# A change to a kernel

A Trainium2 kernel in raw Bass. Each change is traced through the code before it is run; then its result is given, and at the end why.

## The inputs

From the reference program:

~~~python
kernel_name = 'mk_gnn_resnorm_d4_gnn_r64_f66bf6'
~~~

The reference program's inputs, by name, type and shape:

~~~text
x: float32 [100000, 64]
src: int32 [25000]
dst: int32 [25000]
edge_attr_3: float32 [25000, 3]
L0_gnn_Wd1: float32 [3, 64]
L0_gnn_bd1: float32 [64]
L0_gnn_g1: float32 [64]
L0_gnn_b1: float32 [64]
L0_gnn_Wd2: float32 [64, 64]
L0_gnn_bd2: float32 [64]
L0_gnn_g2: float32 [64]
L0_gnn_b2: float32 [64]
L0_gnn_W1: float32 [64, 64]
L0_gnn_W2: float32 [64, 64]
L0_gnn_W3: float32 [64, 64]
L1_gnn_W_l: float32 [64, 64]
L1_gnn_W_r: float32 [64, 64]
L1_gnn_b: float32 [64]
L1_gnn_gamma: float32 [64]
L1_gnn_beta: float32 [64]
L2_gnn_W: float32 [1, 128]
L2_gnn_b: float32 [1]
L3_gnn_W1: float32 [128, 64]
L3_gnn_b1: float32 [128]
L3_gnn_W2: float32 [128, 128]
L3_gnn_b2: float32 [128]
L3_gnn_W3: float32 [64, 128]
L3_gnn_b3: float32 [64]
~~~

## The kernel

This version passes the check below. Parts that the changes do not touch are left out, as marked.

~~~python
import math
import concourse.bass as bass
from concourse import mybir
from contextlib import ExitStack
F32 = mybir.dt.float32
I32 = mybir.dt.int32
BF16 = mybir.dt.bfloat16
F16 = mybir.dt.float16
U8 = mybir.dt.uint8
ALU = mybir.AluOpType
ACT = mybir.ActivationFunctionType
AX = mybir.AxisListType.X
N = 100000
E = 25000
C = 64
H = 128
P = 128
CT = 4
CE = CT * P
ITERS = -(-E // (2 * CE))
EP = ITERS * 2 * CE
NT = EP // P
ST = 10
NODE_ROWS = 8
DN = P * NODE_ROWS
D_FULL = N // DN
D_REST = (N - D_FULL * DN) // NODE_ROWS
D_ITERS = D_FULL // 2
BLOCKS_G1, BLOCKS_OU = 21, 47
# ... lines 30 to 35 stand in the diff
EPS = 1e-5
BIG = 1e30
GELU = "gelu_and_others"
LN_EXP = "natural_log_exp_and_others"
class Plan:
    def __init__(self, nc, ctx):
        self.nc, self.ctx = nc, ctx
    def sb(self, name, shape, dt=F32):
        return self.ctx.enter_context(self.nc.sbuf_tensor(name, shape, dt))
    def dram(self, name, shape, dt=F32):
        return self.nc.dram_tensor(name, shape, dt, kind="Internal").ap()
class Stage:
# ... lines 48 to 53 left out
    def sb(self, name, shape, dt=F32):
        return self.ctx.enter_context(self.nc.sbuf_tensor(f"{self.name}_{name}", shape, dt))
    def ps(self, name, shape, dt=F32):
        return self.ctx.enter_context(self.nc.psum_tensor(f"{self.name}_{name}", shape, dt))
    def sem(self, name):
        s = self.nc.alloc_semaphore(f"{self.name}_{name}")
        self.sems.append(s)
        return s
    def pair(self, name):
        return [self.sem(f"{name}0"), self.sem(f"{name}1")]
# ... lines 64 to 69 left out
def groups(ap, n):
    return ap.rearrange("p (n f) -> p n f", n=n)
def over(ap, f):
    return ap.unsqueeze(2).to_broadcast([ap.shape[0], ap.shape[1], f])
def row(ap, n):
    return ap.rearrange("(a n) -> a n", a=1)
def build(nc, a, out):
    ctx = ExitStack()
    with ctx:
        k = Plan(nc, ctx)
        k.ident = k.sb("ident", [P, P])
        k.ones = k.sb("ones", [P, H])
        k.same = k.sb("same", [P, EP + 4], U8)
        k.last = k.sb("last", [P, NT])
        k.src = k.sb("src", [P, NT], I32)
        k.dst = k.sb("dst", [P, NT], I32)
# ... lines 86 to 94 left out
        k.center = k.sb("center", [P, P])
# ... lines 96 to 116 left out
        k.gram = k.sb("gram", [P, P + 1])
# ... lines 118 to 121 left out
        k.t1 = k.dram("t1", (2 * EP, C)); k.d1 = k.t1
# ... lines 123 to 143 left out
def by_chunk(ap):
    return ap.rearrange("(i t p) f -> i p t f", t=CT, p=P)
def one(ap, i):
    v = ap[bass.ds(i, 1)]
    return v.rearrange("a p t f -> (a p) t f")
def index_stage(nc, k, a):
    Q = NT // 2
    with Stage(nc, "ix") as g:
        ends = g.sb("ends", [Q, 6, 2 * P], I32)
# ... lines 153 to 171 left out
        zeros = g.sem("zeros"); made = g.sem("made")
        dstp = a["dstp"]
        with nc.Block() as block:
# ... lines 175 to 224 left out
            def _(pool):
                gp = nc.gpsimd
# ... lines 227 to 274 left out
            def _(dve):
# ... lines 276 to 281 left out
                v.tensor_copy(endf[:, 2, :], ends[:, 2, :]).then_inc(esteps, 1)
# ... lines 283 to 289 left out
                for n, dst in enumerate((k.dst, k.put, k.src, k.last)):
                    v.tensor_copy(dst[:, :].rearrange("p (q h) -> p h q", h=2), pT[n // 2][:, n % 2, :, :])\
                        .then_inc(tables, 1)
                v.tensor_copy(endf[:, 4, :], ends[:, 4, :])
                v.tensor_tensor(fore[:, :], ends[:, 4, :], ends[:, 5, :], ALU.not_equal)
# ... lines 295 to 317 left out
                for n in range(2):
                    i = v.tensor_copy(crow[:, n, 0:Q], pr[n][:, :])
                i.then_inc(dsteps, 1)
                dve.wait_ge(dsteps, 2)
                v.tensor_tensor_scan(crow[:, 2, 1:Q + 1], crow[:, 1, 0:Q], crow[:, 0, 0:Q], 0.0, ALU.mult, ALU.add)\
# ... lines 323 to 364 left out
                v.memset(k.center[:, :], 0.0)
                v.memset(k.halves[:, :], 0.0).then_inc(made, 1)
                dve.wait_ge(made, 1)
                for h in range(2):
                    v.memset(k.halves[C * h:C * h + C, h:h + 1], 1.0)
                    v.tensor_scalar(k.center[C * h:C * h + C, C * h:C * h + C],
                                    k.ident[C * h:C * h + C, C * h:C * h + C], -1.0 / C, None, ALU.add)
def reuse(eng, sem, value):
    if not (isinstance(value, int) and value == 0):
        eng.wait_ge(sem, value)
def last_of(j, b):
    return 2 * j + (b + 1)
# ... lines 377 to 395 stand in the diff
        pool.sem_inc(self.passed, 1)
        for t in range(CT):
            for h in range(2):
# ... lines 399 to 406 stand in the diff
    with Stage(nc, "mg") as g:
        pair = lambda name, shape, dt=F32: [g.sb(f"{name}{b}", shape, dt) for b in range(2)]
        attr = g.sb("attr", [P, QUARTER * CE])
        turned_w = g.sb("turned_w", [C, 100])
        inner, mean4 = g.sb("inner", [100, 100]), g.sb("mean4", [100, 100])
# ... lines 412 to 428 left out
        names = ("wide_blank", "wide_in", "ones_in", "attr_in", "blank", "summed_w", "centered_w", "w_turned", "w_flat", "w_inner", "blocks",
                 "inner_in", "product", "prod", "var", "clamped", "ln", "rstd", "scaled0",
                 "first", "gelu1", "second", "added", "sq", "sumsq", "var_ln", "dev", "scaled", "turned", "gelu2",
                 "numbered", "ranks_in", "sides", "values", "equal", "ranked", "own_f", "found_in", "place_in",
                 "same_in", "zero_in", "pos_in")
        e = {n: g.sem(n) for n in names}
        y_in = [g.sem(f"y_in{n}") for n in range(4)]
        with nc.Block() as block:
            @block.gpsimd
            def _(pool):
                gp = nc.gpsimd
                gp.iota(rank_i[:, :], pattern=[[0, 1]], base=1, channel_multiplier=1).then_inc(e["numbered"], 1)
# ... lines 441 to 450 stand in the diff
                    if u >= 4:
                        sp.wait_ge(e["equal"], u - 3)
                    sp.dma_start(y[u % 4][:, :], row(k.wanted[u * CE:(u + 1) * CE], CE).to_broadcast([P, CE]))\
                        .then_inc(y_in[u % 4], 16)
                sp.wait_ge(e["ones_in"], 1)
# ... lines 456 to 469 left out
            def _(pe):
                t = nc.tensor
                def first(j, hf):
                    m = 2 * j + hf
                    reuse(pe, e["gelu1"], max(0, m - 1))
                    for b in range(2):
                        h, at = divmod(2 * j + b, QUARTER)
                        i = t.matmul(pt[hf][C * b:C * b + C, 0:HALF], wide[:, h, :],
                                     attr[0:100, at * CE + hf * HALF:at * CE + hf * HALF + HALF], start=True, stop=True)
                    i.then_inc(e["first"], 1)
                def second(j, hf):
                    m = 2 * j + hf
                    pe.wait_ge(e["gelu1"], m + 1)
                    reuse(pe, e["added"], max(0, m - 1))
# ... lines 484 to 486 left out
                    i.then_inc(e["second"], 1)
# ... lines 488 to 495 left out
                def ranks(u):
                    pe.wait_ge(e["equal"], u + 1)
                    for n in range(CT):
                        cols = slice(n * P, n * P + P)
                        at = u * CT + n
                        t.matmul(prn[:, at, 0:1], E_[u % 2][:, cols], rank[:, :], start=False, stop=False,
                                 skip_group_check=True)
                        for h in range(2):
                            i = t.matmul(prn[:, at, 1:2], sg[u % 3][h][:, cols], one16[:, :], start=False, stop=False,
# ... lines 505 to 606 left out
            def _(dve):
                v = nc.vector
                def center_weights():
                    parts = [(k.wd1[32 * n:32 * n + 4, :], 32 * n, 4) for n in range(4)] + \
                        [(k.wd2[C * h:C * h + C, C * h:C * h + C], C * h, C) for h in range(2)]
                    for w, first, rows in parts:
                        at = rowsum[first:first + rows, 0:1] if rows == 4 else rowsum[first:first + rows, 1:2]
# ... lines 614 to 617 left out
                    for w, first, rows in parts:
                        at = rowsum[first:first + rows, 0:1] if rows == 4 else rowsum[first:first + rows, 1:2]
# ... lines 620 to 631 left out
                def sums(j):
                    for hf in range(2):
                        m = 2 * j + hf
                        dve.wait_ge(e["sq"], m + 1)
                        v.tensor_reduce(out=q[:, m * CT:(m + 1) * CT], in_=groups(zq[hf][:, :], CT), op=ALU.add,
                                        axis=AX).then_inc(e["sumsq"], 1)
# ... lines 638 to 652 left out
                for n in range(4):
                    at = slice(32 * n, 32 * n + 4)
                    v.memset(mean4[at, at], 1.0 / C).then_inc(e["inner_in"], 1)
                dve.wait_ge(e["w_inner"], 1)
                for n in range(4):
                    at = slice(32 * n, 32 * n + 4)
                    v.tensor_copy(inner[at, at], pz[1][at, at]).then_inc(e["inner_in"], 1)
                dve.wait_ge(e["attr_in"], 64)
                for c in range(QUARTER + 2):
# ... lines 662 to 666 left out
                    if c >= 2:
                        at = attr[0:100, (c - 2) * CE:(c - 1) * CE]
# ... lines 669 to 708 left out
class NodeLane:
    def __init__(self, nc, g, k, x, first, count):
        self.nc, self.k, self.x, self.first, self.count = nc, k, x, first, count
        F = NODE_ROWS * C
        self.X = [[g.sb(f"nx{w}{b}", [P, F]) for b in range(2)] for w in range(2)]
        self.Z = [g.sb(f"nz{b}", [P, NODE_ROWS // 2 * (P + 1)]) for b in range(2)]
        self.Q = [g.sb(f"nq{b}", [P, F]) for b in range(2)]
        self.ZT = [g.sb(f"nzt{b}", [P, F]) for b in range(2)]
        self.st = [g.sb(f"nst{b}", [P, 3, NODE_ROWS]) for b in range(2)]
# ... lines 718 to 752 left out
    def dve_center(self, dve, i, w):
        v, d, G = self.nc.vector, self.d, NODE_ROWS
        for b in range(2):
            p = self.parts(i, b)
            dve.wait_ge(self.x_in[w][b], 8 * i + (8 if w else 16))
            v.tensor_reduce(out=self.st[b][0:p, 0, :], in_=groups(self.X[w][b][0:p, :], G), op=ALU.add, axis=AX)\
                .then_inc(d["sum"], 1)
        for b in range(2):
            p = self.parts(i, b)
            dve.wait_ge(d["sum"], last_of(i, b))
            v.scalar_tensor_tensor(groups(self.X[w][b][0:p, :], G), over(self.st[b][0:p, 0, :], C), -1.0 / C,
                                   groups(self.X[w][b][0:p, :], G), ALU.mult, ALU.add).then_inc(d["cen"], 1)
    def act_square(self, act, i, w):
        d = self.d
        for b in range(2):
            p = self.parts(i, b)
            act.wait_ge(d["cen"], last_of(i, b))
            reuse(act, d["sumsq"], 2 * i)
            self.nc.scalar.activation(self.Q[b][0:p, :], self.X[w][b][0:p, :], ACT.Square).then_inc(d["sq"], 1)
    def dve_sumsq(self, dve, i):
        d = self.d
        for b in range(2):
            p = self.parts(i, b)
            dve.wait_ge(d["sq"], last_of(i, b))
            self.nc.vector.tensor_reduce(out=self.st[b][0:p, 1, :], in_=groups(self.Q[b][0:p, :], NODE_ROWS),
                                         op=ALU.add, axis=AX).then_inc(d["sumsq"], 1)
    def act_dev(self, act, i):
        s, d = self.nc.scalar, self.d
        for b in range(2):
            p = self.parts(i, b)
            act.wait_ge(d["sumsq"], last_of(i, b))
            s.activation(self.st[b][0:p, 1, :], self.st[b][0:p, 1, :], ACT.Ln, scale=1.0 / C, bias=self.k.eps[0:p, 0:1])\
                .then_inc(d["ln"], 1)
        for b in range(2):
            p = self.parts(i, b)
            act.wait_ge(d["ln"], last_of(i, b))
            s.activation(self.st[b][0:p, 2, :], self.st[b][0:p, 1, :], ACT.Exp, scale=-0.5).then_inc(d["dev"], 1)
    def dve_norm(self, dve, i, w):
        d = self.d
        for b in range(2):
            p = self.parts(i, b)
            dve.wait_ge(d["dev"], last_of(i, b))
            if not isinstance(i, int) or i >= 1:
                dve.wait_ge(d["gram"], last_of(i, b) - 2)
                dve.wait_ge(self.x1_out[b], 16 * i)
            self.nc.vector.tensor_tensor(
# ... lines 799 to 801 left out
                .to_broadcast([p, NODE_ROWS // 2, 2, C]), ALU.mult).then_inc(d["norm"], 1)
    def pe_turn(self, pe, i, b):
        d, p = self.d, self.parts(i, b)
        pe.wait_ge(d["norm"], last_of(i, b))
        if p == P:
            reuse(pe, d["flat"], 2 * i + b)
            for n in range(NODE_ROWS // 2):
                s = self.nc.tensor.transpose(self.pXT[:, n * P:n * P + P], self.Z[b][:, n * (P + 1):n * (P + 1) + P],
                                             self.k.ident[:, :])
            s.then_inc(d["turned"], 1)
    def pe_gram(self, pe, i, b, pG):
        p = self.parts(i, b)
        for n in range(NODE_ROWS // 2):
            rows = self.Z[b][0:p, n * (P + 1):(n + 1) * (P + 1)]
            s = self.nc.tensor.matmul(pG, rows[:, 0:P], rows, start=False, stop=False, skip_group_check=True)
        s.then_inc(self.d["gram"], 1)
    def act_flat(self, act, i, b):
        d = self.d
        if self.parts(i, b) == P:
            act.wait_ge(d["turned"], last_of(i, b))
            if not isinstance(i, int) or i >= 1:
                act.wait_ge(self.turned_out[b], 16 * i)
            self.nc.scalar.activation(self.ZT[b][:, :], self.pXT[:, :], ACT.Copy).then_inc(d["flat"], 1)
def attention_stage(nc, k, a):
    with Stage(nc, "at") as g:
        pairs = lambda name, shape, dt=F32: [g.sb(f"{name}{b}", shape, dt) for b in range(2)]
        both = lambda name, shape, dt=F32: [pairs(f"{name}{w}", shape, dt) for w in range(2)]
        early = k.early
        W, got = early.W, early.got
        twice = g.sb("twice", [P, P])
        upper = g.sb("upper", [P, P])
        XF = pairs("XF", [P, CE])
        anew = pairs("anew", [P, CE])
        L = pairs("L", [P, CE])
        M = pairs("M", [P, CE + 1])
        A = pairs("A", [P, CE])
        S = pairs("S", [P, CE])
        Y = both("Y", [P, 2 * CT * C])
        N1 = pairs("N1", [P, 2 * CT * C])
        Q = pairs("Q", [P, 2 * CT * C])
# ... lines 842 to 848 stand in the diff
        zero = g.sb("zero", [1, 2 * (P + 1)])
        pA = [g.ps(f"pA{b}", [P, CE]) for b in range(2)]
        pL = [g.ps(f"pL{b}", [P, CE]) for b in range(2)]
        pV = [g.ps(f"pV{b}", [P, CE]) for b in range(2)]
        pG = g.ps("pG", [P, 2, P + 1])
# ... lines 854 to 863 stand in the diff
            @block.gpsimd
            def _(pool):
# ... lines 866 to 884 stand in the diff
                def edges(q, r):
# ... lines 886 to 892 stand in the diff
                            sp.dma_start(one(by_chunk(k.d1), 2 * r + b), groups(Z[b][:, :], CT)).then_inc(d1_out[b], 16)
                def step(q, r, w, more=True):
                    if q is not None and more:
                        lane.sp_load(sp, q + 1, 1 - w)
                    if r is not None:
# ... lines 898 to 905 left out
                with sp.Fori(0, ITERS // 2 - 2) as j:
# ... lines 907 to 911 left out
                for b in range(2):
                    sp.wait_ge(s1_out[b], 16 * ITERS)
# ... lines 914 to 916 left out
            def _(pe):
                t = nc.tensor
                def step(q, r, w):
                    if q is not None:
                        for b in range(2):
                            pe.wait_ge(got[w][b], seen(q, w, 32 * CT))
# ... lines 923 to 929 stand in the diff
                        for b in range(2):
                            pe.wait_ge(e["ends"], last_of(q, b))
# ... lines 932 to 937 stand in the diff
                        for b in range(2):
                            t.matmul(pL[b][:, :], twice[rows[b], :], z[rows[b], :], start=False, stop=True,
                                     skip_group_check=True)
                        for b in range(2):
                            t.matmul(pV[b][:, :], upper[rows[b], :], z[rows[b], :], start=False, stop=True,
                                     skip_group_check=True).then_inc(e["products"], 1)
# ... lines 944 to 958 stand in the diff
                            i.then_inc(e["gram"], 1)
                        lane.pe_turn(pe, r, 1)
                        lane.pe_gram(pe, r, 1, pG[:, 1, :])
                pe.wait_ge(e["starts"], 10)
                pe.wait_ge(ones_z, 2)
# ... lines 964 to 968 left out
            def _(act):
                s = nc.scalar
                s.preload_act_table_set(LN_EXP)
                def step(q, r, w):
                    first = [] if q is None else range(2)
                    second = [] if r is None else range(2)
                    for b in first:
                        act.wait_ge(e["turned"], last_of(q, b))
                        s.activation(XF[b][:, :], pA[b][:, :], ACT.Copy).then_inc(e["ends"], 1)
                    for b in first:
                        reuse(act, e["maxed"], 2 * q)
# ... lines 980 to 988 stand in the diff
                        act.wait_ge(e["sumsq"], last_of(q, b))
                        s.activation(st[b][:, 1, :], st[b][:, 1, :], ACT.Ln, scale=1.0 / C, bias=k.eps[:, 0:1])\
                            .then_inc(e["ln"], 1)
                    for b in first:
                        act.wait_ge(e["ln"], last_of(q, b))
                        s.activation(st[b][:, 2, :], st[b][:, 1, :], ACT.Exp, scale=-0.5).then_inc(e["dev"], 1)
                    for b in second:
                        act.wait_ge(e["back"], last_of(r, b))
                        reuse(act, e["ratio"], 2 * r)
                        s.activation(groups(D[b][:, :], CT), ends(pA[b])[:, :, 0, :], ACT.Ln).then_inc(e["lnsum"], 1)
                    for b in second:
# ... lines 1000 to 1005 left out
                    for b in first:
                        act.wait_ge(e["diffs"], last_of(q, b))
                        s.activation(L[b][:, :], A[b][:, :], ACT.Relu).then_inc(e["bent"], 1)
                        s.activation(A[b][:, :], A[b][:, :], ACT.Relu, scale=-1.0).then_inc(e["bent"], 1)
                    for b in second:
                        act.wait_ge(e["zcen"], last_of(r, b))
                        reuse(act, e["zsumsq"], 2 * r)
                        s.activation(R[b][:, :], Z[b][:, :], ACT.Square).then_inc(e["zsq"], 1)
                    for b in first:
                        act.wait_ge(e["bent"], 4 * q + (2 * b + 2))
                        s.activation(A[b][:, :], A[b][:, :], ACT.Exp, scale=-1.0).then_inc(e["decay"], 1)
                    for b in second:
# ... lines 1018 to 1020 left out
                    for b in second:
                        act.wait_ge(e["zln"], last_of(r, b))
                        s.activation(zt[b][:, 2, :], zt[b][:, 1, :], ACT.Exp, scale=-0.5).then_inc(e["zdev"], 1)
                    for b in first:
                        s.activation(L[b][:, :], L[b][:, :], ACT.Exp, scale=-1.0).then_inc(e["weights"], 1)
# ... lines 1026 to 1029 left out
            def _(dve):
# ... lines 1031 to 1046 left out
                def step(q, r, w):
                    first = [] if q is None else range(2)
                    second = [] if r is None else range(2)
                    for b in second:
                        dve.wait_ge(e["weights"], last_of(r, b))
                        v.tensor_tensor(L[b][high, :], L[b][high, :], pV[b][high, :], ALU.mult)\
                            .then_inc(e["weighed"], 1)
                    for b in second:
                        dve.wait_ge(e["weighed"], last_of(r, b))
# ... lines 1056 to 1076 stand in the diff
                            .then_inc(e["sumsq"], 1)
                    if r is not None:
                        lane.dve_norm(dve, r, 1 - w)
                    for b in first:
                        dve.wait_ge(e["products"], last_of(q, b))
                        v.tensor_copy(M[b][:, 0:1], M[1 - b][:, CE:CE + 1])
                        dve.wait_ge(e["anew"], last_of(q, b))
                        v.tensor_tensor_scan(M[b][:, 1:CE + 1], pL[b][:, :], anew[b][:, :], M[1 - b][:, CE:CE + 1],
                                             ALU.max, ALU.add).then_inc(e["maxed"], 1)
                        dve.wait_ge(e["maxed"], last_of(q, b))
                    for b in first:
                        v.tensor_tensor(A[b][:, :], M[b][:, 0:CE], pL[b][:, :], ALU.subtract)\
                            .then_inc(e["diffs"], 1)
                    if q is not None:
                        lane.dve_sumsq(dve, q)
                    for b in second:
                        dve.wait_ge(e["sums"], last_of(r, b))
                        reuse(dve, d1_out[b], 16 * r)
                        v.tensor_tensor(groups(Z[b][:, :], CT), ends(pA[b])[:, :, 1, :], groups(D[b][:, :], CT),
# ... lines 1096 to 1102 stand in the diff
                        v.tensor_reduce(out=zt[b][:, 0, :], in_=groups(Z[b][:, :], CT), op=ALU.add, axis=AX)\
                            .then_inc(e["zsum"], 1)
                    for b in second:
                        dve.wait_ge(e["zsum"], last_of(r, b))
                        v.scalar_tensor_tensor(groups(Z[b][:, :], CT), over(zt[b][:, 0, :], C), -1.0 / C,
                                               groups(Z[b][:, :], CT), ALU.mult, ALU.add).then_inc(e["zcen"], 1)
                    for b in second:
                        dve.wait_ge(e["zsq"], last_of(r, b))
                        v.tensor_reduce(out=zt[b][:, 1, :], in_=groups(R[b][:, :], CT), op=ALU.add, axis=AX)\
# ... lines 1112 to 1118 stand in the diff
                        dve.wait_ge(e["zdev"], last_of(r, b))
                        v.tensor_tensor(groups(Z[b][:, :], CT), groups(Z[b][:, :], CT), over(zt[b][:, 2, :], C),
                                        ALU.mult).then_inc(e["znorm"], 1)
                by_step(dve, step)
                dve.wait_ge(e["gram"], 2 * ITERS)
                dve.wait_ge(lane.d["gram"], 2 * ITERS)
                v.memset(k.gram[:, :], 0.0).then_inc(lowered, 1)
                v.tensor_copy(lower[:, :, :], pG[C:P, :, :]).then_inc(lowered, 1)
                dve.wait_ge(lowered, 2)
                for at, from_ in ((slice(0, C), slice(C, P)), (slice(P, P + 1), slice(P, P + 1))):
                    g0 = k.gram[0:C, at]
                    v.tensor_tensor(g0, pG[0:C, 1, at], lower[:, 1, from_], ALU.add).then_inc(lowered, 1)
                dve.wait_ge(lowered, 4)
                for at in (slice(0, C), slice(P, P + 1)):
                    v.tensor_tensor(k.gram[0:C, at], k.gram[0:C, at], pG[0:C, 0, at], ALU.subtract).then_inc(lowered, 1)
                dve.wait_ge(lowered, 6)
                for at, from_ in ((slice(0, C), slice(C, P)), (slice(P, P + 1), slice(P, P + 1))):
                    v.tensor_tensor(k.gram[0:C, at], k.gram[0:C, at], lower[:, 0, from_], ALU.subtract)\
                        .then_inc(lowered, 1)
def by_step(eng, step):
    assert ITERS % 2 == 1
# ... lines 1140 to 1142 left out
    with eng.Fori(0, ITERS // 2 - 1) as j:
# ... lines 1144 to 1152 left out
def by_ring(eng, step):
    assert ITERS % 2 == 1
    for q in range(3):
        step(q, q % 2)
    with eng.Fori(0, ITERS // 2 - 1) as j:
        step(2 * j + 3, 1)
        step(2 * j + 4, 0)
def by_two(eng, step):
    step(0, 0)
    step(1, 1)
    with eng.Fori(0, ITERS // 2 - 1) as j:
# ... lines 1164 to 1166 left out
def again(q):
    return not isinstance(q, int) or q >= 2
def stage_columns(nc, cols, w, columns, staged, q):
    nc.gpsimd.tensor_copy(cols[w][:, :], columns[:, bass.ds(2 * CT * q, 2 * CT)]).then_inc(staged, 1)
def gather_rows(nc, pool, cols, passed, table, slot, turned, got, bound, q, w, b):
    if not isinstance(q, int) or q >= 2:
        pool.wait_ge(turned, 2 * q + (b - 3))
    pool.sem_inc(passed, 1)
    for t in range(CT):
        c = b * CT + t
        nc.gpsimd.indirect_dma_start(out=slot(w, b, t), out_offset=None, in_=table,
                                     in_offset=bass.IndirectOffsetOnAxis(ap=cols[w][:, c:c + 1], axis=0),
                                     bounds_check=bound, oob_is_err=False).then_inc(got[w][b], 16)
def gather_loop(nc, pool, k, cols, staged, passed, table, slot, turned, got, bound):
    def step(q, w, more=True):
        pool.wait_ge(staged, q + 1)
        gather_rows(nc, pool, cols, passed, table, slot, turned, got, bound, q, w, 0)
        if more:
            if not isinstance(q, int) or q >= 1:
                for b in range(2):
                    pool.wait_ge(got[1 - w][b], ring_count(q - 1, 1 - w, 16 * CT))
            stage_columns(nc, cols, 1 - w, k.pos, staged, q + 1)
        gather_rows(nc, pool, cols, passed, table, slot, turned, got, bound, q, w, 1)
    stage_columns(nc, cols, 0, k.pos, staged, 0)
    for q in range(3):
        step(q, q % 2)
    with pool.Fori(0, ITERS // 2 - 2) as j:
# ... lines 1194 to 1197 left out
def dense_rows(ap, c):
    first = N - DN if isinstance(c, int) and c == D_FULL else c * DN
    return ap[bass.ds(first, DN)].rearrange("(p n) f -> p (n f)", n=NODE_ROWS)
def one_block(ap, c):
    return ap[bass.ds(c, 1)].rearrange("a p f -> (a p) f")
class DenseLane:
    def __init__(self, nc, g, k, n):
        G, F = NODE_ROWS, NODE_ROWS * C
        self.nc, self.k = nc, k
        sb = lambda name, shape: g.sb(f"{name}{n}", shape)
        self.X = [sb(f"X{w}_", [P, F]) for w in range(2)]
        self.X3 = [sb(f"X3{w}_", [P, F]) for w in range(2)]
        self.XF = [sb(f"XF{w}_", [P, F]) for w in range(2)]
        self.U, self.Q, self.T, self.R, self.UF, self.E, self.O, self.ZF = (
            sb(name, [P, F]) for name in ("U", "Q", "T", "R", "UF", "E", "O", "ZF"))
        self.Q4, self.Y = sb("Q4", [P, F]), sb("Y", [P, F])
        self.H1, self.H2 = sb("H1", [P, 2, F]), sb("H2", [P, 2, F])
        self.st = sb("st", [P, 8, G])
# ... lines 1216 to 1286 left out
        e, st, s = self.e, self.st, self.nc.scalar
# ... lines 1288 to 1291 left out
        e, st, s = self.e, self.st, self.nc.scalar
# ... lines 1293 to 1317 left out
        e, st, s = self.e, self.st, self.nc.scalar
# ... lines 1319 to 1323 left out
        e, st, s = self.e, self.st, self.nc.scalar
# ... lines 1325 to 1434 left out
        e, st, s = self.e, self.st, self.nc.scalar
# ... lines 1436 to 1439 left out
        e, st, s = self.e, self.st, self.nc.scalar
# ... lines 1441 to 1448 left out
class LaneOrder:
    def __init__(self, lane, first, count):
        self.lane, self.first, self.count = lane, first, count
    def of(self, q):
        return tuple(q - d if 0 <= q - d < self.count else None for d in range(3))
    def run(self, eng, step):
        last = self.count - 2 + self.count % 2
# ... lines 1456 to 1479 left out
class LateOrder(LaneOrder):
    def run_late(self, eng, step, late):
        last = 2 * ITERS
# ... lines 1483 to 1510 left out
def override_rows(nc, pool, k, table, width, idx, landing, sems, trips, bound):
    gp = nc.gpsimd
    with pool.Fori(0, trips) as j:
        for b in range(2):
            pool.wait_ge(sems["copied"][b], 16 * j)
            gp.tensor_copy(idx[b][:, :], k.pos[:, bass.ds((2 * j + b) * CT, CT)]).then_inc(sems["staged"], 1)
        for b in range(2):
            pool.wait_ge(sems["staged"], last_of(j, b))
            pool.wait_ge(sems["landed"][b], 16 * j + 16)
            pool.sem_inc(sems["passed"], 1)
            for t in range(CT):
                gp.indirect_dma_start(out=landing[b][:, t * width:(t + 1) * width], out_offset=None, in_=table,
                                      in_offset=bass.IndirectOffsetOnAxis(ap=idx[b][:, t:t + 1], axis=0),
                                      bounds_check=bound, oob_is_err=False).then_inc(sems["got"][b], 16)
def ends(t):
    return t[:, :].rearrange("p (t w c) -> p t w c", t=CT, w=2)
def mean_stage(nc, k, a):
    with Stage(nc, "me") as g:
        pairs = lambda name, shape, dt=F32: [g.sb(f"{name}{b}", shape, dt) for b in range(2)]
        both = lambda name, shape, dt=F32: [pairs(f"{name}{w}", shape, dt) for w in range(2)]
        W = both("W", [P, CT * C])
        X = both("X", [P, CE])
        S = pairs("S", [C, CE])
        XM = pairs("XM", [P, CT * (P + 1)])
        pA = [g.ps(f"pA{b}", [C, CE]) for b in range(2)]
# ... lines 1536 to 1539 left out
        first = ITERS
        count = NODE_PAIRS - first
        lane = NodeLane(nc, g, k, a["x"], first, count)
        got, d1_in, agg_out = ([g.pair(f"{n}{w}_") for w in range(2)] for n in ("got", "d1_in", "agg_out"))
# ... lines 1544 to 1558 left out
        with nc.Block() as block:
            @block.gpsimd
            def _(pool):
                bound = pool.to_reg(2 * EP - 1)
# ... lines 1563 to 1640 left out
            def _(dve):
# ... lines 1642 to 1649 left out
                def step(q, r, w):
# ... lines 1651 to 1654 left out
                    for b in range(2):
                        at = bass.ds((2 * q + b) * CE, CE)
# ... lines 1657 to 1751 left out
def update_stage(nc, k):
    Q2 = NT // 2
    G = 2 * CT
    with Stage(nc, "up") as g:
        pairs = lambda name, shape, dt=F32: [g.sb(f"{name}{b}", shape, dt) for b in range(2)]
        both = lambda name, shape, dt=F32: [pairs(f"{name}{w}", shape, dt) for w in range(2)]
        X = [pairs(f"X{w}_", [P, CE]) for w in range(4)]
        R = [pairs(f"R{w}_", [P, CT * C]) for w in range(4)]
        XF = pairs("XF", [P, 6 * P])
        U = both("U", [P, G * C])
        Q = pairs("Q", [P, G * C])
# ... lines 1763 to 1767 left out
        st = pairs("st", [P, 5, G])
# ... lines 1769 to 1776 left out
        Y = both("Y", [P, G * C])
# ... lines 1778 to 1798 left out
        with nc.Block() as block:
# ... lines 1800 to 1890 left out
            def _(act):
# ... lines 1892 to 1917 left out
                def dev(r, b):
# ... lines 1919 to 1947 left out
            def _(dve):
# ... lines 1949 to 1972 left out
                def norm(r, x, b):
# ... lines 1974 to 2035 left out
def attention2_stage(nc, k):
    Q2 = NT // 2
    G = 2 * CT
    with Stage(nc, "a2") as g:
# ... lines 2040 to 2044 left out
        S = [g.sb(f"S{b}", [C, CE]) for b in range(2)]
# ... lines 2046 to 2048 left out
        st = g.sb("st", [P, 2, G])
# ... lines 2050 to 2058 left out
        pA = [g.ps(f"pA{b}", [P, CE]) for b in range(2)]
# ... lines 2060 to 2064 left out
        with nc.Block() as block:
# ... lines 2066 to 2089 left out
            def _(pe):
# ... lines 2091 to 2121 left out
                def back(q, w):
# ... lines 2123 to 2274 left out
def gcn1_stage(nc, k, out):
    with Stage(nc, "g1") as g:
        pairs = lambda name, shape, dt=F32: [g.sb(f"{name}{b}", shape, dt) for b in range(2)]
        both = lambda name, shape, dt=F32: [pairs(f"{name}{w}", shape, dt) for w in range(2)]
        W = both("W", [P, CE])
# ... lines 2280 to 2283 left out
        pA = [g.ps(f"pA{b}", [P, CE]) for b in range(2)]
# ... lines 2285 to 2287 left out
        got, own_in = ([g.pair(f"{n}{w}_") for w in range(2)] for n in ("got", "own_in"))
# ... lines 2289 to 2291 left out
        with nc.Block() as block:
            @block.gpsimd
            def _(pool):
                bound = pool.to_reg(2 * EP - 1)
# ... lines 2296 to 2337 left out
            def _(pe):
# ... lines 2339 to 2356 left out
                def target(q, w, b):
# ... lines 2358 to 2437 left out
            def _(dve):
# ... lines 2439 to 2441 left out
                def scan(q, w, b):
                    at = bass.ds((2 * q + b) * CE, CE)
# ... lines 2444 to 2487 left out
def gcn2_stage(nc, k):
    with Stage(nc, "g2") as g:
        pairs = lambda name, shape, dt=F32: [g.sb(f"{name}{b}", shape, dt) for b in range(2)]
        both = lambda name, shape, dt=F32: [pairs(f"{name}{w}", shape, dt) for w in range(2)]
        W = both("W", [P, CT * H])
# ... lines 2493 to 2495 left out
        S = pairs("S", [P, CE])
# ... lines 2497 to 2499 left out
        Z = pairs("Z", [P, 2 * CT * C])
        pS = [g.ps(f"pS{b}", [P, CE]) for b in range(2)]
        pD = [g.ps(f"pD{b}", [P, CE]) for b in range(2)]
        got, own_in = ([g.pair(f"{n}{w}_") for w in range(2)] for n in ("got", "own_in"))
# ... lines 2504 to 2507 left out
        with nc.Block() as block:
            @block.gpsimd
            def _(pool):
                bound = pool.to_reg(2 * EP - 1)
# ... lines 2512 to 2619 left out
            def _(dve):
# ... lines 2621 to 2623 left out
                def scan(q, b):
                    at = bass.ds((2 * q + b) * CE, CE)
# ... lines 2626 to 2651 left out
def output_stage(nc, k, a, out):
    with Stage(nc, "ou") as g:
        pairs = lambda name, shape, dt=F32: [g.sb(f"{name}{b}", shape, dt) for b in range(2)]
        both = lambda name, shape, dt=F32: [pairs(f"{name}{w}", shape, dt) for w in range(2)]
        W = both("W", [P, CE])
# ... lines 2657 to 2661 left out
        Q = pairs("Q", [P, CT * C])
        st = pairs("st", [P, 5, CT])
# ... lines 2664 to 2670 left out
        staged = g.sem("staged"); sent = g.sem("sent"); passed = g.sem("passed")
        pA = [g.ps(f"pA{b}", [P, CE]) for b in range(2)]
# ... lines 2673 to 2675 left out
        got, own_in, x3_in, scattered = ([g.pair(f"{n}{w}_") for w in range(2)]
# ... lines 2677 to 2679 left out
        with nc.Block() as block:
            @block.gpsimd
            def _(pool):
                in_tables, in_out = pool.to_reg(2 * EP - 1), pool.to_reg(N - 1)
                def scatter(q, w):
# ... lines 2685 to 2693 left out
                    for b in range(2):
                        pool.wait_ge(copied, last_of(q, b))
                        pool.sem_inc(passed, 1)
                        for t in range(CT):
                            c = b * CT + t
                            nc.gpsimd.indirect_dma_start(
                                out=out, out_offset=bass.IndirectOffsetOnAxis(ap=ways[w][:, c:c + 1], axis=0),
                                in_=F[w][b][:, t * C:(t + 1) * C], in_offset=None,
                                bounds_check=in_out, oob_is_err=False).then_inc(scattered[w][b], 16)
# ... lines 2703 to 2917 left out
            def _(dve):
# ... lines 2919 to 2924 left out
                def scan(q, b):
                    at = bass.ds((2 * q + b) * CE, CE)
# ... lines 2927 to 2988 left out
                def sumsq(f):
# ... lines 2990 to 2993 left out
                def norm(f):
                    for b in range(2):
                        dve.wait_ge(e["dev"], last_of(f, b))
                        v.tensor_tensor(part(f, b), O4(b), over(st[b][:, 4, :], C), ALU.mult).then_inc(e["norm"], 1)
# ... lines 2998 to 3042 left out
def dense_stage(nc, k, out):
    G = NODE_ROWS
    with Stage(nc, "de") as g:
        a, b = DenseLane(nc, g, k, 0), DenseLane(nc, g, k, 1)
        W = g.sb("W", [P, G * C])
        V = [g.sb(f"V{h}", [P, CT * C]) for h in range(2)]
        cols = [g.sb(f"cols{w}", [P, G], I32) for w in range(2)]
        got, kept = g.pair("got"), g.pair("kept")
        staged = g.sem("staged"); passed = g.sem("passed"); weighed = g.sem("weighed"); dotted = g.sem("dotted")
        pairs = (FIRST_G1 + 1) // 2
        assert (FIRST_G1 + 1) % 2 == 0 and pairs % 2 == 1
        def second(i):
# ... lines 3055 to 3066 left out
        with nc.Block() as block:
            @block.gpsimd
            def _(pool):
                bound = pool.to_reg(2 * EP - 1)
# ... lines 3071 to 3074 left out
                def gather(q, w, h):
                    if not isinstance(q, int) or q >= 1:
                        pool.wait_ge(kept[h], q)
                    pool.sem_inc(passed, 1)
                    for t in range(CT):
                        nc.gpsimd.indirect_dma_start(
                            out=V[h][:, t * C:t * C + C], out_offset=None, in_=k.t2,
                            in_offset=bass.IndirectOffsetOnAxis(ap=cols[w][:, h * CT + t:h * CT + t + 1], axis=0),
                            bounds_check=bound, oob_is_err=False).then_inc(got[h], 16)
                        if t == 1:
                            if h == 1:
                                keep(q, 0)
                            elif not isinstance(q, int) or q >= 1:
                                keep(q - 1, 1)
# ... lines 3089 to 3306 left out
~~~

## The check

Each version is built for the chip and then run in the instruction-level simulator with its race detector on. The run must end, and the outputs must be finite and agree with the reference within bounds. A version can fail by a data race, a semaphore race, a deadlock, NaN or inf, wrong values, a read of memory that it has not written, or a refusal by the build. The simulator fills memory that was never written with NaN and refuses most reads of bytes that still belong to an earlier tile.

## Change 1, to the kernel above

~~~diff
--- before.py
+++ after.py
@@ -30,6 +30,7 @@
 FIRST_OU = D_FULL - BLOCKS_OU
 FIRST_G1 = FIRST_OU - BLOCKS_G1
 NONE = 1 << 20
+RING = 8
 BEFORE = P + 1
 QUARTER = -(-2 * ITERS // 4)
 NODE_PAIRS = D_FULL // 2 + 1
@@ -377,19 +378,22 @@
 class EarlyRows:
     def __init__(self, nc, g, k, table):
         self.nc, self.k, self.table = nc, k, table
-        self.W = [[g.sb(f"W{w}{b}", [P, 2 * CT * C]) for b in range(2)] for w in range(2)]
+        self.W = [[g.sb(f"W{w}{b}", [P, 2 * CT * C]) for b in range(2)] for w in range(RING)]
         self.idx = [g.sb(f"idx{w}", [P, 4 * CT], I32) for w in range(2)]
         self.got = [g.pair(f"got{w}_") for w in range(2)]
         self.zeros, self.staged, self.passed = g.sem("zeros"), g.sem("staged"), g.sem("passed")
     def clear(self, pool):
-        for w in range(2):
+        for w in range(RING):
             for b in range(2):
                 self.nc.gpsimd.memset(self.W[w][b][:, :], 0.0).then_inc(self.zeros, 1)
-        pool.wait_ge(self.zeros, 4)
-    def stage(self, q, w):
+        pool.wait_ge(self.zeros, 2 * RING)
+    def stage(self, pool, q, w):
+        if not isinstance(q, int) or q >= 2:
+            for b in range(2):
+                pool.wait_ge(self.got[w % 2][b], 16 * CT * q - (0 if w % 2 == 0 else 16 * CT))
         gp, at = self.nc.gpsimd, bass.ds(2 * CT * q, 2 * CT)
-        gp.tensor_copy(self.idx[w][:, 0:2 * CT], self.k.src[:, at])
-        gp.tensor_copy(self.idx[w][:, 2 * CT:4 * CT], self.k.dst[:, at]).then_inc(self.staged, 1)
+        gp.tensor_copy(self.idx[w % 2][:, 0:2 * CT], self.k.src[:, at])
+        gp.tensor_copy(self.idx[w % 2][:, 2 * CT:4 * CT], self.k.dst[:, at]).then_inc(self.staged, 1)
     def bring(self, pool, bound, q, w, b):
         if b == 0:
             pool.wait_ge(self.staged, q + 1)
@@ -399,8 +403,8 @@
                 c = (2 * h + b) * CT + t
                 self.nc.gpsimd.indirect_dma_start(
                     out=self.W[w][b][:, (2 * t + h) * C:(2 * t + h + 1) * C], out_offset=None, in_=self.table,
-                    in_offset=bass.IndirectOffsetOnAxis(ap=self.idx[w][:, c:c + 1], axis=0),
-                    bounds_check=bound, oob_is_err=False).then_inc(self.got[w][b], 16)
+                    in_offset=bass.IndirectOffsetOnAxis(ap=self.idx[w % 2][:, c:c + 1], axis=0),
+                    bounds_check=bound, oob_is_err=False).then_inc(self.got[w % 2][b], 16)
 def edge_stage(nc, k, a):
     UNITS = 2 * ITERS
     HALF = CE // 2
@@ -441,10 +445,11 @@
                 gp.iota(own_i[:, :], pattern=[[P, NT]], base=EP, channel_multiplier=1).then_inc(e["numbered"], 1)
                 k.early.clear(pool)
                 bound = pool.to_reg(N - 1)
-                for w in range(2):
-                    k.early.stage(w, w)
-                    for b in range(2):
-                        k.early.bring(pool, bound, w, w, b)
+                k.early.stage(pool, 0, 0)
+                for q in range(RING):
+                    k.early.bring(pool, bound, q, q, 0)
+                    k.early.stage(pool, q + 1, q + 1)
+                    k.early.bring(pool, bound, q, q, 1)
             @block.sync
             def _(sp):
                 def wanted(u):
@@ -842,7 +847,6 @@
         Z = pairs("Z", [P, CT * C])
         R = pairs("R", [P, CT * C])
         D = pairs("D", [P, CT * C])
-        em = pairs("em", [P, CT * C])
         st = pairs("st", [P, 3, 2 * CT])
         zt = pairs("zt", [P, 3, CT])
         lower = g.sb("lower", [C, 2, P + 1])
@@ -854,10 +858,12 @@
         lane = NodeLane(nc, g, k, a["x"], 0, ITERS)
         s1_out = g.pair("s1_out"); d1_out = g.pair("d1_out")
         summing = g.sem("summing"); ones_z = g.sem("ones_z"); lowered = g.sem("lowered"); blank = g.sem("blank")
-        e = {n: g.sem(n) for n in ("starts", "turned", "ends", "anew", "products", "maxed", "diffs", "bent", "weights", "decay", "weighed", "summed", "back",
-                                   "ratio", "added", "sum", "cen", "sq", "sumsq", "ln", "dev", "norm", "masked",
+        e = {n: g.sem(n) for n in ("starts", "turned", "ends", "anew", "shown", "products", "maxed", "diffs", "bent", "weights", "decay", "weighed", "summed", "back",
+                                   "ratio", "added", "cen", "sq", "sumsq", "ln", "dev", "masked", "norm",
                                    "gram", "lnsum", "sums", "zsum", "zcen", "zsq", "zsumsq", "zln", "zdev", "znorm")}
         low, high = slice(0, C), slice(C, P)
+        by_end = lambda ap: ap.rearrange("p (w t c) -> p w t c", w=2, c=C)
+        by_chunk_first = lambda ap: ap.rearrange("p (t w c) -> p w t c", w=2, c=C)
         def seen(q, w, per):
             return per // 2 * q + (per // 2 if w else per)
         with nc.Block() as block:
@@ -866,19 +872,15 @@
                 bound = pool.to_reg(N - 1)
                 def gather(q, w, more=True):
                     for b in range(2):
-                        pool.wait_ge(e["turned"], 2 * q + (b - 3))
-                        pool.wait_ge(e["cen"], 2 * q + (b - 3))
+                        pool.wait_ge(e["turned"], 2 * q + (b + 1 - 2 * RING))
                         early.bring(pool, bound, q, w, b)
                         if b == 0 and more:
-                            for bb in range(2):
-                                pool.wait_ge(got[1 - w][bb], seen(q - 1, 1 - w, 32 * CT))
-                            early.stage(q + 1, 1 - w)
-                for bb in range(2):
-                    pool.wait_ge(got[0][bb], seen(0, 0, 32 * CT))
-                early.stage(2, 0)
-                with pool.Fori(0, ITERS // 2 - 1) as j:
-                    gather(2 * j + 2, 0)
-                    gather(2 * j + 3, 1)
+                            early.stage(pool, q + 1, w + 1)
+                trips = (ITERS - 1 - RING) // RING
+                assert ITERS == RING * (trips + 1) + 1 and RING % 2 == 0
+                with pool.Fori(0, trips) as j:
+                    for w in range(RING):
+                        gather(RING * j + (RING + w), w)
                 gather(ITERS - 1, 0, more=False)
             @block.sync
             def _(sp):
@@ -886,7 +888,7 @@
                     if q is not None:
                         for b in range(2):
                             sp.wait_ge(e["norm"], last_of(q, b))
-                            sp.dma_start(one(by_chunk(k.t1), 2 * q + (b + 2 * ITERS)), ends(N1[b])[:, :, 0, :]).then_inc(s1_out[b], 16)
+                            sp.dma_start(one(by_chunk(k.t1), 2 * q + (b + 2 * ITERS)), groups(N1[b][:, 0:CT * C], CT)).then_inc(s1_out[b], 16)
                     if r is not None:
                         for b in range(2):
                             sp.wait_ge(e["znorm"], last_of(r, b))
@@ -923,7 +925,7 @@
                             if q >= 2:
                                 pe.wait_ge(e["ratio"], 2 * q - 2)
                             for n in range(CT):
-                                i = t.transpose(pA[b][:, n * P:n * P + P], W[w][b][:, n * P:n * P + P], k.ident[:, :])
+                                i = t.transpose(pA[b][:, n * P:n * P + P], W[q % RING][b][:, n * P:n * P + P], k.ident[:, :])
                             i.then_inc(e["turned"], 1)
                         z = k.z[:, q * CE:(q + 1) * CE]
                         rows = low, high
@@ -932,6 +934,12 @@
                             reuse(pe, e["diffs"], 2 * q)
                             t.matmul(pL[b][:, :], k.w_logit[:, :], XF[b][:, :], start=True, stop=False,
                                      skip_group_check=True)
+                        for b in range(2):
+                            for n in range(CT):
+                                i = t.matmul(pA[b][:, n * P:n * P + P], XF[b][:, n * P:n * P + P], k.center[:, :],
+                                             start=True, stop=True)
+                            i.then_inc(e["shown"], 1)
+                        for b in range(2):
                             reuse(pe, e["weighed"], 2 * q)
                             t.matmul(pV[b][:, :], k.w_value[:, :], XF[b][:, :], start=True, stop=False,
                                      skip_group_check=True)
@@ -944,15 +952,17 @@
                     if r is not None:
                         for b in range(2):
                             pe.wait_ge(e["summed"], last_of(r, b))
+                            if q is not None:
+                                pe.wait_ge(e["sq"], last_of(q, b))
                             for n in range(CT):
                                 i = t.transpose(pA[b][:, n * P:n * P + P], S[b][:, n * P:n * P + P], k.ident[:, :])
                             i.then_inc(e["back"], 1)
                         lane.pe_turn(pe, r, 0)
                         lane.pe_gram(pe, r, 0, pG[:, 1, :])
                         for b in range(2):
-                            pe.wait_ge(e["masked"], last_of(r, b))
+                            pe.wait_ge(e["norm"], last_of(r, b))
                             for n in range(CT // 2):
-                                m = em[b][:, n * P:n * P + P]
+                                m = N1[b][:, CT * C + n * P:CT * C + n * P + P]
                                 t.matmul(pG[:, 0, 0:P], m, m, start=False, stop=False, skip_group_check=True)
                                 i = t.matmul(pG[:, 0, P:P + 1], m, k.ones[:, 0:1], start=False, stop=False,
                                              skip_group_check=True)
@@ -980,9 +990,13 @@
                         s.activation(anew[b][:, :], k.same[:, bass.ds((2 * q + b) * CE + 1, CE)], ACT.Copy,
                                      scale=BIG, bias=-BIG).then_inc(e["anew"], 1)
                     for b in first:
-                        act.wait_ge(e["cen"], last_of(q, b))
+                        act.wait_ge(e["shown"], last_of(q, b))
+                        if not isinstance(q, int) or q >= 2:
+                            act.wait_ge(e["added"], 2 * q + (b - 3))
+                            act.wait_ge(e["norm"], 2 * q + (b - 3))
+                        s.activation(by_end(Y[w][b][:, :]), by_chunk_first(pA[b][:, :]), ACT.Copy).then_inc(e["cen"], 1)
                         reuse(act, e["sumsq"], 2 * q)
-                        s.activation(Q[b][:, :], Y[w][b][:, :], ACT.Square).then_inc(e["sq"], 1)
+                        s.activation(by_end(Q[b][:, :]), by_chunk_first(pA[b][:, :]), ACT.Square).then_inc(e["sq"], 1)
                     if q is not None:
                         lane.act_square(act, q, w)
                     for b in first:
@@ -1056,21 +1070,8 @@
                         v.tensor_tensor_scan(S[b][:, :], A[b][:, :], L[b][:, :], S[1 - b][:, CE - 1:CE],
                                              ALU.mult, ALU.add).then_inc(e["summed"], 1)
                         dve.wait_ge(e["summed"], last_of(r, b))
-                    for b in first:
-                        dve.wait_ge(got[w][b], seen(q, w, 32 * CT))
-                        v.tensor_reduce(out=st[b][:, 0, :], in_=groups(W[w][b][:, :], 2 * CT), op=ALU.add, axis=AX)\
-                            .then_inc(e["sum"], 1)
-                    for b in first:
-                        dve.wait_ge(e["sum"], last_of(q, b))
-                        v.scalar_tensor_tensor(groups(Y[w][b][:, :], 2 * CT), over(st[b][:, 0, :], C), -1.0 / C,
-                                               groups(W[w][b][:, :], 2 * CT), ALU.mult, ALU.add).then_inc(e["cen"], 1)
                     if q is not None:
                         lane.dve_center(dve, q, w)
-                    for b in second:
-                        reuse(dve, e["gram"], 2 * r)
-                        v.tensor_tensor(groups(em[b][:, :], CT), ends(N1[b])[:, :, 1, :],
-                                        over(k.last[:, bass.ds((2 * r + b) * CT, CT)], C), ALU.mult)\
-                            .then_inc(e["masked"], 1)
                     for b in first:
                         dve.wait_ge(e["sq"], last_of(q, b))
                         v.tensor_reduce(out=st[b][:, 1, :], in_=groups(Q[b][:, :], 2 * CT), op=ALU.add, axis=AX)\
@@ -1096,7 +1097,7 @@
                                         ALU.mult).then_inc(e["ratio"], 1)
                     for b in second:
                         dve.wait_ge(e["ratio"], last_of(r, b))
-                        v.tensor_tensor(groups(Z[b][:, :], CT), groups(Z[b][:, :], CT), ends(Y[1 - w][b])[:, :, 1, :],
+                        v.tensor_tensor(groups(Z[b][:, :], CT), groups(Z[b][:, :], CT), groups(Y[1 - w][b][:, CT * C:], CT),
                                         ALU.add).then_inc(e["added"], 1)
                     for b in second:
                         dve.wait_ge(e["added"], last_of(r, b))
@@ -1112,7 +1113,14 @@
                             .then_inc(e["zsumsq"], 1)
                     for b in first:
                         dve.wait_ge(e["dev"], last_of(q, b))
+                        target = st[b][:, 2, CT:]
+                        v.tensor_tensor(target, target, k.last[:, bass.ds((2 * q + b) * CT, CT)], ALU.mult)\
+                            .then_inc(e["masked"], 1)
+                    for b in first:
+                        dve.wait_ge(e["masked"], last_of(q, b))
+                        dve.wait_ge(e["cen"], last_of(q, b))
                         reuse(dve, s1_out[b], 16 * q)
+                        reuse(dve, e["gram"], 2 * q)
                         v.tensor_tensor(groups(N1[b][:, :], 2 * CT), groups(Y[w][b][:, :], 2 * CT),
                                         over(st[b][:, 2, :], C), ALU.mult).then_inc(e["norm"], 1)
                     for b in second:
~~~

### Trace

1. Hunks in diff order.
   - `RING = 8` is added.
   - EarlyRows: `W` grows from 4 to 16 tiles of [128, 512] F32. `clear` waits for 16. `stage` gains `got` waits. `idx` and `got` are indexed by `w % 2`.
   - Edge stage: eight trips are brought early and `stage` runs up to trip 8.
   - Attention names: `em` and `sum` go, `shown` comes, with two rearranging lambdas.
   - Pool loop: rolled by 8, with one `turned` wait.
   - Sync: s1 is stored from the first half of `N1`.
   - PE: `W[q % RING]`; `shown` matmuls into `pA`; a `sq` wait before `back`; gram is read from `N1`.
   - ACT: `cen` and `sq` now read `pA`.
   - DVE: the centring and `em` blocks are removed, `Y` is read in halves, and a mask is applied to `st` before `norm`.

2. Constants. E = 25000 and CE = 512, so ITERS = ceil(25000/1024) = 25. trips = (25-1-8)//8 = 2, and 8*3+1 = 25, so the assert holds. Pool covers q = 8..23, then q = 24 with w = 0, and 24 % 8 = 0 matches PE's `W[q % RING]`. PE's `if q >= 2` and `k.z[:, q*CE:...]` use q as a plain integer.

3. Does `stage` overwrite `idx` in use? Each trip adds 2*4*16 = 128 to `got[q%2][b]`. Stage 2 waits for 128 (trip 0). Stage 3 waits for 192-64 = 128 (trip 1). Stage 8 waits for 512 (trips 0, 2, 4, 6). Stage 24 waits for 1536 = 12*128. With w = 7 the call passes w+1 = 8, and 8 % 2 = 0 is the right slot. All counts are exact.

4. Can trips mix on one `got`? Trip 2's gathers follow stage 2, which waited for all 128 of trip 0 on both b. The full count therefore belongs to finished gathers, and PE's `seen` values (128, 128, 256, ...) are each met by one set.

5. Is `W` reused too soon? At q = 8, b = 0 Pool waits `turned` >= 16+1-16 = 1, which is the transpose of trip 0, b = 0. For b = 1 it waits for 2. At q = 24 it waits for 33 and 34, which are trip 16. The DVE readers of `W` were removed, so PE is the only reader shown. `clear` makes 16 increments and waits for 16.

6. `shown` values. The transpose puts (w c) features on partitions, and ACT copies them to `XF`. XF.T @ center gives [edge, (w c)], and `k.center` is ident minus 1/64 in both diagonal blocks and zero elsewhere, so this is centring. `by_chunk_first(pA)` and `by_end(Y)` are both [128, 2, 4, 64]. `Y` becomes w-major; `groups(N1[b][:, 0:CT*C])`, `Y[..][:, CT*C:]` and `N1[b][:, CT*C + n*P...]` follow that layout. `st[b][:, 2, CT:]` is [128, 4], matching the `k.last` slice.

7. `Y` reuse. At q, ACT waits `added` and `norm` >= 2q+b-3 = last_of(q-2, b). Both readers of that slot are covered. `norm` waits `masked`, `cen`, `s1_out` and `gram` >= 2q, so `N1` is not overwritten under PE or the store.

8. Deadlock? In step q, PE's `back` needs `sq` q. ACT's `sq` needs `shown` q, issued earlier on PE, plus `sumsq` of step q-1. DVE's `norm` q needs `gram` 2q, which PE makes from `norm` r = q-1 and the lane's norm r, issued earlier on DVE. No cycle appears in the printed lines.

9. `pA` ownership, steady state. In step q the chain on bank `pA[b]` is:
   - transpose q writes it, and ACT `ends` reads it;
   - `shown` q writes it, and ACT `cen` and `sq` read it;
   - `back` r writes it, and ACT `lnsum` and DVE `ratio` read it.

   `shown` follows PE's wait for `ends`. `back` follows the new `pe.wait_ge(e["sq"], last_of(q, b))`. Transpose q follows `ratio` >= 2q-2. At q = 2 that is 2, meaning r = 0 is consumed, and `back` 0 in step 1 had waited `sq` of trip 1. At q = 24 it is 46, which works the same way.

10. First trips: what orders transpose 1 after the reads of `shown` 0? In step 0 r must be None, since no trip -1 exists, so the whole `if r is not None` block is skipped along with its `sq` wait. After `shown` 0, PE meets `reuse(pe, e["weighed"], 0)`, which waits for nothing, then the pV, `twice` and `upper` matmuls, with no wait printed. Step 1 then starts with `pe.wait_ge(got[1][b], 128)`. `if q >= 2:` is false, and PE goes straight to `t.transpose(pA[b]..., W[1][b]...)`.

11. Could something else close it? `got[1]` comes from Pool's gathers, issued in the edge stage and independent of ACT's `cen` or `sq`. The `ends` waits in step 0 cover only ACT's earlier copy. `reuse(pe, e["diffs"], 2)` in step 1 does depend on later work, but it stands after these transposes. In the old kernel `ends` was the only read of `pA` in step 0, so q = 1 needed no wait. The change adds two ACT reads of the bank: `s.activation(by_end(Y...), by_chunk_first(pA[b]...))` and the Square. Nothing orders them before PE's write. The PE driver lines 964 to 968 are left out, but the waits inside `step` are all printed and the `q >= 2` form shows that q = 1 is meant to pass unguarded.

12. Effect. PE writes and ACT reads all four quadrants of one bank with no order. The Trainium skill's PSUM page says such an overlap is a collision error, not an arbitrated access, and that synchronisation must be per bank and quadrant. Whether six fp32 matmuls delay PE enough on one schedule does not create an ordering.

13. Last step: q is None, so `back` 24 has no `sq` wait, but step 24 already waited `sq` 24 on both b. `summed` 24 comes after `ratio` 23 in DVE's stream. This end holds.

14. Space: `W` adds 24 KiB and `em` returns 2 KiB. The total cannot be formed from the printed tiles, so a build refusal remains only a smaller risk. `pA` adds no bank. ACT reading PSUM and PE writing PSUM are legal, and the new outputs are F32.

15. Weighing: ring arithmetic, layouts and reuse of `Y` and `N1` hold. The one gap is the unguarded q = 1 transpose into `pA[b]` against ACT's `cen` and `sq` reads of trip 0, present on every schedule as a missing order. The race detector is expected to report it as a PE write against a ScalarE read in PSUM.

Verdict before the run: it fails with a data race (chance of passing: 12 in 100).

### Result

The version failed with a data race.

~~~text
PsumBankConflict: PSUM bank conflict (core 0): PE WRITE(at_pA0) and the earlier Activation READ(at_pA0) both use PSUM bank 0, partitions 0-31, and nothing orders them: the earlier instruction is Activation instruction #303 and engine PE is only synchronized with Activation instructions through #299.
Prior Instruction I-6111 : ACT Activation out=[dt.float32@at_Q0_set:[[512, 128], [1, 512]]] in=[dt.float32@at_pA0_set:[[512, 128], [64, 2], [128, 4], [1, 64]], 0, 1, 0] func=ActivationFunctionType.Square  update:S[at_sq]++1
Current Instruction I-4240 :  PE Matmult wait:S[fr_got1_0]>=128 out=[dt.float32@at_pA0_set:[[512, 128], [1, 128]]] in=[dt.float32@ident_set:[[128, 128], [1, 128]], dt.float32@fr_W10_set:[[512, 128], [1, 128]]] start_tensor_calc=True stop_tensor_calc=True is_transpose=True tile_size=(128, 128) tile_position=(0, 0) 
~~~

## Trying a fix

Step 10 found it: the PE WRITE to at_pA0 is the q = 1 transpose, waiting only for fr_got1_0 >= 128. The READ is Activation #303, the new Square; PE is synchronized through #299. Missing is PE's wait for `sq` of trip 0 before each bank's second transpose.

~~~diff
--- before.py
+++ after.py
@@ -925,4 +925,6 @@
                             if q >= 2:
                                 pe.wait_ge(e["ratio"], 2 * q - 2)
+                            elif q == 1:
+                                pe.wait_ge(e["sq"], last_of(0, b))
                             for n in range(CT):
                                 i = t.transpose(pA[b][:, n * P:n * P + P], W[q % RING][b][:, n * P:n * P + P], k.ident[:, :])
~~~

The Square is the last read of each bank in step 0, and the copy for `cen` stands before it, so `sq` >= 1 and >= 2 cover both. Trip 0's Square needs only `shown` of step 0, so no cycle arises. Later trips already wait in the `back` block. What remains is a second fault that this one hid, likely in left-out driver lines or in the new ordering of `gram` and `norm`. Chance of passing: 82 in 100.

The patched version passed the check.

The patched version passes, which confirms the missing wait; it was not run on a chip. The patch cures the fault and keeps the whole change. It gives up only the overlap of trip 1's transposes into a bank with trip 0's `cen` and `sq` reads of it. In the cause, "each bank's second transpose" is false: a trip makes CT = 4 transposes per bank, and the wait stands before the first of trip 1's four.

## Why change 1 failed

The deciding rule, from the Trainium skill's PSUM page, is that two engines on one bank and quadrant must be ordered. Before the change, the only read of the bank ahead of trip 1's transposes was trip 0's copy into `XF`. PE's wait for `ends` in step 0 ordered it. By that page a chip that overlaps them raises `PSUM_COLLISION` and readers mostly get wrong data.

The trace in hindsight. The forecast was right. Steps 10 and 11 decided it. The `cen` copy and `pA1` were exposed in the same way by the printed lines, though the message does not name them. Step 10 inferred that trip 0 has no `r`, with the driver left out; the message fits that inference. The pass of the patched version settles step 14's doubt about space, since the repair allocates nothing, and for the simulator it supports the ring counts (512 at stage 8, 1536 at stage 24), the w-major layout, the `Y` and `N1` reuse, and the absence of a deadlock.

To carry over. When a change adds readers to a PSUM bank inside a software pipeline, check each later write of that bank in the first trips as well, where the block holding the new wait may be skipped and a `q >= 2` guard does not yet apply.
